# A change to a kernel

A Trainium2 kernel in raw Bass. Each change is traced through the code before it is run; then its result is given, and at the end why.

## The inputs

From the reference program:

~~~python
kernel_name = 'mk_dlrm_tower_d1_rec_r8_e5a876'
~~~

The reference program's inputs, by name, type and shape:

~~~text
dense_ctx: float32 [512, 16]
ids: int32 [512, 40]
tbl_0: float32 [1000, 16]
tbl_1: float32 [12500, 16]
tbl_2: float32 [125000, 16]
tbl_3: float32 [125000, 16]
tbl_4: float32 [1250, 16]
tbl_5: float32 [125000, 16]
tbl_6: float32 [12500, 16]
tbl_7: float32 [1000, 16]
tbl_8: float32 [125000, 16]
tbl_9: float32 [12500, 16]
tbl_10: float32 [1000, 16]
tbl_11: float32 [12500, 16]
tbl_12: float32 [125000, 16]
tbl_13: float32 [12500, 16]
tbl_14: float32 [1000, 16]
tbl_15: float32 [1250, 16]
tbl_16: float32 [1250, 16]
tbl_17: float32 [1250, 16]
tbl_18: float32 [125000, 16]
tbl_19: float32 [1250, 16]
tbl_20: float32 [12500, 16]
tbl_21: float32 [1000, 16]
tbl_22: float32 [12500, 16]
tbl_23: float32 [12500, 16]
tbl_24: float32 [1250, 16]
tbl_25: float32 [125000, 16]
tbl_26: float32 [12500, 16]
tbl_27: float32 [125000, 16]
tbl_28: float32 [12500, 16]
tbl_29: float32 [125000, 16]
tbl_30: float32 [1000, 16]
tbl_31: float32 [1000, 16]
tbl_32: float32 [1250, 16]
tbl_33: float32 [1250, 16]
tbl_34: float32 [1000, 16]
tbl_35: float32 [125000, 16]
tbl_36: float32 [125000, 16]
tbl_37: float32 [1250, 16]
tbl_38: float32 [1250, 16]
tbl_39: float32 [125000, 16]
W_top1: float32 [400, 512]
b_top1: float32 [512]
W_top2: float32 [512, 256]
b_top2: float32 [256]
W_top3: float32 [256, 1]
L0_rec_k0: float32 [128, 40, 40]
L0_rec_k1: float32 [128, 128, 40]
L0_rec_k2: float32 [128, 128, 40]
~~~

## The kernel

This version passes the check below. Parts that the changes do not touch are left out, as marked.

~~~python
from contextlib import ExitStack
import concourse.bass as bass
from concourse import mybir
B, M, D, H = 512, 40, 16, 128
P = 128
BT = B // P
KB = P // D
NK = P // KB
DG = 4
GROUPS = NK // DG
COLS = DG * P
GB = DG * KB
SH = 3
LOW = 64
ROWS = SH * M
NPAIR = (M // 2 + 1) // SH
MB = COLS // H
NB = M // MB
NQ = DG * NB
READERS = ("VSVSVSVSVS", "VSVSSVSVSS")
OWNER = "".join(READERS[j % 2] for j in range(DG))
RANK = [OWNER[:q].count(OWNER[q]) for q in range(NQ)]
V_AT = [OWNER[:NB * j].count("V") for j in range(DG + 1)]
S_AT = [OWNER[:NB * j].count("S") for j in range(DG + 1)]
ADD_AT = [S_AT[j] - j for j in range(DG + 1)]
NV, NS, NADD = V_AT[DG], S_AT[DG], ADD_AT[DG]
SECOND_Q = (1, 4, 8, 11, 15, 18, 22)
PROD_Q = tuple(q + 1 for q in SECOND_Q)
HIGH_Q = tuple(q + 3 for q in SECOND_Q)
LOW_Q = tuple(q + 4 for q in SECOND_Q)
PAIR_Q = tuple(q + 8 for q in SECOND_Q)
HR = 3
X0_COLS_Q = (28, 29, 31, 32)
X0_OUT_Q = (29, 31, 33, 35)
SR = next(r for r in range(8, NADD + 1) if NADD % r == 0)
REDUCE_Q = 5
GATHER_AT = (0, 10, 22, 34, M)
GW = KB * M + KB
F1, F2 = 512, 256
ND = 16
O1, O2 = F1 // P, F2 // P
F32 = mybir.dt.float32
F32R = mybir.dt.float32r
I32 = mybir.dt.int32
ALU = mybir.AluOpType
ACT = mybir.ActivationFunctionType
AX = mybir.AxisListType
def build(nc, ids, tables, dense_t, k0a, k0b, k1, k2, w1, w1d, b1, w2, b2, w3, ident_in, mask_in, select_in, out):
    with ExitStack() as ctx:
        def sb(name, shape, dt=F32):
            return ctx.enter_context(nc.sbuf_tensor(name, shape, dt))
        def sem(name):
            return ctx.enter_context(nc.semaphore(name))
# ... lines 54 to 59 left out
        w1_sb = sb("w1_sb", [P, 3, F1])
# ... lines 61 to 67 left out
        emb = sb("emb", [P, M * D])
        x0_g = sb("x0_g", [P, NK, M])
        x0_rep = sb("x0_rep", [ROWS, COLS])
        x0_and_dense = sb("x0_and_dense", [LOW + ND, P * D])
# ... lines 72 to 77 left out
        x1_hi = sb("x1_hi", [H, COLS], F32R)
        x1_lo = sb("x1_lo", [H, COLS], F32R)
        z0_sb = sb("z0_sb", [H, P])
        scaled = sb("scaled", [P, SR, COLS])
        sums = sb("sums", [P, DG, 2 * MB, H])
        x2_k = sb("x2_k", [P, DG, H])
        blocks = sb("blocks", [P, 2, DG, GW])
        gram = sb("gram", [H, NK, GW])
        z1_sb = sb("z1_sb", [H, P])
        z2_sb = sb("z2_sb", [H, P])
        h1_sb = sb("h1_sb", [P, O1, P])
        h2_sb = sb("h2_sb", [P, O2, P])
        y_sb = sb("y_sb", [1, P])
# ... lines 91 to 97 left out
        ps = [ctx.enter_context(nc.psum_tensor(n, [P, COLS], F32))
              for n in ("ps_yv0", "ps_yv1", "ps_ys0", "ps_ys1", "ps_s0", "ps_s1", "ps_x1", "ps_tail")]
        ps_yv, ps_ys, ps_s, ps_x1, ps_tail = ps[0:2], ps[2:4], ps[4:6], ps[6], ps[7]
# ... lines 101 to 131 left out
        x2_ready = sem("x2_ready")
        x0g_full = sem("x0g_full")
        x0g_ready = sem("x0g_ready")
        blocks_in = sem("blocks_in")
        gram_full = sem("gram_full")
        gram_ready = sem("gram_ready")
        z0_ready = sem("z0_ready")
        z1_ready = sem("z1_ready")
        z2_full = sem("z2_full")
        z2_ready = sem("z2_ready")
        dense_in = sem("dense_in")
        h1_full = sem("h1_full")
        h1_ready = sem("h1_ready")
        h2_full = sem("h2_full")
        h2_ready = sem("h2_ready")
        y_full = sem("y_full")
        y_ready = sem("y_ready")
        y_stored = sem("y_stored")
        emb_v = emb[:].rearrange("p (m d) -> p m d", d=D)
# ... lines 151 to 155 left out
        def _(sp):
            for dst, src in ((ident, ident_in), (mask, mask_in)):
                sp.dma_start(dst[:], src).then_inc(small_in, 16)
            for dst, src in ((pairs, k0a), (pairs_b, k0b), (select_stage, select_in)):
                sp.dma_start(dst, src).then_inc(small_in, 16)
            sp.dma_start(k1_stage, k1).then_inc(k1_in, 16)
            for dst, src in ((k2_sb, k2), (w1_sb, w1), (w2_sb, w2), (w3_sb, w3),
                             (b1_sb, b1), (b2_sb, b2)):
                sp.dma_start(dst[:], src).then_inc(late_in, 16)
            sp.dma_start(w1d_sb, w1d).then_inc(late_in, 16)
            def lay_blocks(g, dq):
                sp.wait_ge(x0g_ready, g + 1)
                sp.nop(nofuse=True)
                if isinstance(g, int) and g < 2:
                    sp.wait_ge(blocks_init, 1)
                else:
                    sp.wait_ge(gram_full, (g - 1) * DG)
                    sp.nop(nofuse=True)
                xv = x0_g[:, dq * DG:(dq + 1) * DG, :]
                for i in range(KB):
                    rows = slice(i, P, KB)
                    sp.dma_start(blocks[rows, dq % 2, :, i * M:(i + 1) * M], xv[rows]).then_inc(blocks_in, 16)
            def load_dense(t):
                sp.dma_start(dense_sb, dense_t[:, bass.ds(t * P, P)]).then_inc(dense_in, 16)
            def store_y(t):
                sp.wait_ge(y_ready, t + 1)
                sp.nop(nofuse=True)
                sp.dma_start(out_v[bass.ds(t, 1), :], y_sb[:]).then_inc(y_stored, 16)
                sp.wait_ge(y_stored, 16 * (t + 1))
                sp.nop(nofuse=True)
            def iteration(bt, tail, more):
                for dq in range(GROUPS):
                    if more or dq < GROUPS - 1:
                        lay_blocks(bt * GROUPS + dq + 1, (dq + 1) % GROUPS)
                    if tail and dq == 1:
                        store_y(bt - 1)
                        load_dense(bt)
            load_dense(0)
            lay_blocks(0, 0)
            iteration(0, False, True)
            with sp.Fori(1, BT - 1) as bt:
                iteration(bt, True, True)
            iteration(BT - 1, True, False)
            store_y(BT - 1)
        @block.tensor
        def _(pe):
            def x0_columns(t, c):
                if c == 0:
                    pe.wait_ge(gathered, (t + 1) * M * 16)
                    pe.nop(nofuse=True)
                    if not (isinstance(t, int) and t == 0):
                        pe.wait_ge(prod_ready, t * GROUPS * NPAIR)
                        pe.nop(nofuse=True)
                elif c >= 2:
                    pe.wait_ge(x0t_ready, t * GROUPS + c - 1)
                    pe.nop(nofuse=True)
                for i in range(D // GROUPS):
                    ins = pe.transpose(ps_s[c % 2][0:M, i * P:(i + 1) * P], emb_v[:, :, c * (D // GROUPS) + i],
                                       ident[:])
                ins.then_inc(x0_full, 1)
            def first_fields(L):
                if not (isinstance(L, int) and L == 0):
                    pe.wait_ge(prod_ready, L * NPAIR)
                pe.wait_ge(x0l_ready, L + 1)
                pe.matmul(ps_s[0][0:ROWS, :], select[:, 0:ROWS], x0_split[:],
                          start=True, stop=True).then_inc(rep_full, 1)
            def second_fields(L, t):
                if t == 1:
                    pe.wait_ge(rep_ready, L + 1)
                elif t > 1:
                    pe.wait_ge(prod_ready, L * NPAIR + t - 1)
                pe.matmul(ps_s[(t + 1) % 2][0:ROWS, :], select[:, (t + 1) * ROWS:(t + 2) * ROWS], x0_split[:],
                          start=True, stop=True).then_inc(shift_full, 1)
            def pair_matmul(L, t):
                if t == 0:
                    pe.wait_ge(x1_ready, L)
                pe.wait_ge(prodl_ready, L * NPAIR + t + 1)
                ks = slice(t * H, (t + 1) * H)
                pe.matmul(ps_x1[:], pairs_hi[:, ks], prod_hi[:, t % HR, :], start=(t == 0), stop=False)
                pe.matmul(ps_x1[:], pairs_lo[:, ks], prod_hi[:, t % HR, :], start=False, stop=False)
                pe.matmul(ps_x1[:], pairs_hi[:, ks], prod_lo[:, t % HR, :],
                          start=False, stop=(t == NPAIR - 1)).then_inc(pair_mm, 1)
            def bank(g, q):
                j, n, e = q // NB, q % NB, RANK[q]
                if n == 0:
                    pe.wait_ge(x1l_ready, g * DG + j + 1)
                if not (isinstance(g, int) and g == 0 and e < 2):
                    if OWNER[q] == "V":
                        pe.wait_ge(mac_done, (g * NV + e - 1) * MB)
                    else:
                        pe.wait_ge(scaled_ready, g * NS + e - 1)
                y, full = (ps_yv, yv_full) if OWNER[q] == "V" else (ps_ys, ys_full)
                hi, lo = x1_hi[:, j * P:(j + 1) * P], x1_lo[:, j * P:(j + 1) * P]
                ks = slice(n * COLS, (n + 1) * COLS)
                pe.matmul(y[e % 2][:], hi, k1_hi[:, ks], start=True, stop=False)
                pe.matmul(y[e % 2][:], hi, k1_lo[:, ks], start=False, stop=False)
                pe.matmul(y[e % 2][:], lo, k1_hi[:, ks], start=False, stop=True).then_inc(full, 1)
            def gram_block(g, dq, j):
                n = g * DG + j
                pe.wait_ge(x2_ready, n + 1)
                if j == 0:
                    pe.wait_ge(blocks_in, 16 * KB * (g + 1))
                if not (isinstance(g, int) and g == 0 and j == 0):
                    pe.wait_ge(gram_ready, n)
                pe.matmul(ps_tail[:, 0:GW], x2_k[:, j, :], blocks[:, dq % 2, j, :],
                          start=True, stop=True).then_inc(gram_full, 1)
            def x0_blocks(g, t, dq):
                if dq == 0:
                    pe.wait_ge(x0t_ready, (t + 1) * GROUPS)
                    pe.nop(nofuse=True)
                for j in range(DG):
                    k = dq * DG + j
                    ins = pe.transpose(ps_tail[:, j * M:(j + 1) * M], x0_t[:, k * P:(k + 1) * P], ident[0:M, 0:M])
                ins.then_inc(x0g_full, 1)
            def layer2(t, m0, m1):
                if m0 == 0:
                    pe.wait_ge(gram_ready, (t + 1) * NK)
                for m in range(m0, m1):
                    ins = pe.matmul(ps_tail[:, 0:P].rearrange("o (k b) -> o k b", k=NK), k2_sb[:, m * H:(m + 1) * H],
                                    gram_v[:, :, :, m], start=(m == 0), stop=(m == M - 1))
                if m1 == M:
                    ins.then_inc(z2_full, 1)
            def mlp1(t, o):
                if o == 0:
                    pe.wait_ge(z2_ready, t + 1)
                    pe.wait_ge(z1_ready, t + 1)
                    pe.wait_ge(z0_ready, (t + 1) * GROUPS)
                    pe.wait_ge(dense_in, 16 * (t + 1))
                dst = ps_tail[:, o * P:(o + 1) * P]
                fs = slice(o * P, (o + 1) * P)
                pe.matmul(dst, w1_sb[:, 0, fs], z0_sb[:], start=True, stop=False)
                pe.matmul(dst, w1_sb[:, 1, fs], z1_sb[:], start=False, stop=False)
                pe.matmul(dst, w1d_sb[:, fs], dense_sb, start=False, stop=False)
                ins = pe.matmul(dst, w1_sb[:, 2, fs], z2_sb[:], start=False, stop=True)
                if o == O1 - 1:
                    ins.then_inc(h1_full, 1)
            def mlp2(t, o):
                if o == 0:
                    pe.wait_ge(h1_ready, t + 1)
                for i in range(O1):
                    ins = pe.matmul(ps_tail[:, o * P:(o + 1) * P], w2_sb[:, i, o * P:(o + 1) * P],
                                    h1_sb[:, i, :], start=(i == 0), stop=(i == O1 - 1))
                if o == O2 - 1:
                    ins.then_inc(h2_full, 1)
            def mlp3(t):
                pe.wait_ge(h2_ready, t + 1)
                for i in range(O2):
                    ins = pe.matmul(ps_tail[0:1, 0:P], w3_sb[:, i:i + 1], h2_sb[:, i, :],
                                    start=(i == 0), stop=(i == O2 - 1))
                ins.then_inc(y_full, 1)
            def iteration(bt, tail, more):
                for dq in range(GROUPS):
                    g = bt * GROUPS + dq
                    L = g + 1
                    ahead = more or dq < GROUPS - 1
                    busy = tail and dq == 0
                    for q in range(NQ):
                        bank(g, q)
                        if ahead and q == 0:
                            first_fields(L)
                        if ahead and q in SECOND_Q:
                            second_fields(L, SECOND_Q.index(q))
                        if ahead and q in PAIR_Q:
                            pair_matmul(L, PAIR_Q.index(q))
                        if more and dq == GROUPS - 2 and q in X0_COLS_Q:
                            x0_columns(bt + 1, X0_COLS_Q.index(q))
                        if q == (7 if busy else 10) and not (isinstance(g, int) and g == 0):
                            gram_block(g - 1, (dq - 1) % GROUPS, DG - 1)
                        if busy and 10 <= q < 20:
                            layer2(bt - 1, (q - 10) * M // 10, (q - 9) * M // 10)
                        if q == (28 if busy else 20):
                            if busy:
                                pe.wait_ge(h1_ready, bt)
                            elif tail and dq == 1:
                                pe.wait_ge(y_ready, bt)
                            elif isinstance(g, int) and g == 0:
                                pe.wait_ge(x0g_ready, 1)
                            gram_block(g, dq, 0)
                        if busy and 22 <= q < 22 + O1:
                            mlp1(bt - 1, q - 22)
                        if tail and dq == 1 and q in (13, 14):
                            if q == 13:
                                pe.wait_ge(gram_ready, g * DG)
                            mlp2(bt - 1, q - 13)
                        if tail and dq == 1 and q == 17:
                            mlp3(bt - 1)
                        if ahead and q == (31 if busy else 25):
                            pe.wait_ge(gram_ready, g * DG + 1)
                            pe.nop(nofuse=True)
                            x0_blocks(L, bt + (dq + 1) // GROUPS, (dq + 1) % GROUPS)
                        if q == (34 if busy else 30):
                            if ahead:
                                pe.wait_ge(x0g_ready, g + 2)
                            gram_block(g, dq, 1)
                        if q == 38:
                            gram_block(g, dq, 2)
            pe.wait_ge(small_in, 16 * 5)
            for c in range(GROUPS):
                x0_columns(0, c)
# ... lines 355 to 363 left out
            pe.wait_ge(k1l_ready, 1)
            iteration(0, False, True)
            pe.wait_ge(late_in, 16 * 7)
            with pe.Fori(1, BT - 1) as bt:
                iteration(bt, True, True)
            iteration(BT - 1, True, False)
            t = BT - 1
            gram_block(BT * GROUPS - 1, GROUPS - 1, DG - 1)
            layer2(t, 0, M)
            for o in range(O1):
                mlp1(t, o)
            for o in range(O2):
                mlp2(t, o)
            mlp3(t)
        @block.vector
        def _(dve):
            def macs(g, dq, q):
                j, n, e = q // NB, q % NB, RANK[q]
                dve.wait_ge(yv_full, g * NV + e + 1)
                for i in range(MB):
                    acc = sums[:, j, i, :]
                    y = ps_yv[e % 2][:, i * H:(i + 1) * H]
                    s = x0_g[:, dq * DG + j, n * MB + i:n * MB + i + 1]
                    if e == V_AT[j]:
                        ins = dve.tensor_scalar(acc, y, s, None, ALU.mult)
                    else:
                        dve.wait_ge(mac_done, (g * NV + e - 1) * MB + i + 1)
                        ins = dve.scalar_tensor_tensor(out=acc, in0=y, scalar=s, in1=acc, op0=ALU.mult, op1=ALU.add)
                    ins.then_inc(mac_done, 1)
            def reduce_x2(g, j):
                dve.wait_ge(mac_done, (g * NV + V_AT[j + 1]) * MB)
                dve.wait_ge(pool_added, g * NADD + ADD_AT[j + 1])
                if not (isinstance(g, int) and g == 0):
                    dve.wait_ge(gram_full, (g - 1) * DG + j + 1)
                dve.tensor_reduce(x2_k[:, j, :], sums[:, j].rearrange("p s o -> p o s"),
                                  AX.X, ALU.add).then_inc(x2_ready, 1)
            def product(L, t):
                dve.wait_ge(shift_full, L * NPAIR + t + 1)
                if t == 0:
                    dve.wait_ge(rep_ready, L + 1)
                if t < 2:
                    dve.wait_ge(prodl_ready, L * NPAIR)
                else:
                    dve.wait_ge(prodl_ready, L * NPAIR + t - 1)
                dve.tensor_tensor(prod[:, t % 2, :], ps_s[(t + 1) % 2][0:ROWS, :], x0_rep[:],
                                  ALU.mult).then_inc(prod_ready, 1)
            def product_low(L, t):
                n = L * NPAIR + t
                dve.wait_ge(prodh_ready, n + 1)
                dve.tensor_tensor(prod_lo[:, t % HR, :], prod[:, t % 2, :], prod_hi[:, t % HR, :].bitcast(F32),
                                  ALU.subtract).then_inc(prodl_ready, 1)
            def x0_low(L, dq):
                dve.wait_ge(x0h_ready, L + 1)
                dve.tensor_tensor(x0_split[LOW:LOW + M, :], x0_t[:, dq * COLS:(dq + 1) * COLS],
                                  x0_split[0:M, :].bitcast(F32), ALU.subtract).then_inc(x0l_ready, 1)
            def x1_low(L, j0, j1):
                dve.wait_ge(x1h_ready, L * DG + j1)
                cs = slice(j0 * P, j1 * P)
                dve.tensor_tensor(x1_lo[:, cs], x1_sb[:, cs], x1_hi[:, cs].bitcast(F32),
                                  ALU.subtract).then_inc(x1l_ready, j1 - j0)
            def z0_sum(bt, g, dq):
                dve.wait_ge(x1_ready, g + 1)
                if dq == 0 and not (isinstance(bt, int) and bt == 0):
                    dve.wait_ge(h1_full, bt)
                dve.tensor_reduce(z0_sb[:, dq * GB:(dq + 1) * GB].rearrange("h (k b) -> h k b", k=DG),
                                  x1_sb[:].rearrange("h (k d b) -> h k b d", k=DG, d=D),
                                  AX.X, ALU.add).then_inc(z0_ready, 1)
            def iteration(bt, more):
                for dq in range(GROUPS):
                    g = bt * GROUPS + dq
                    L = g + 1
                    ahead = more or dq < GROUPS - 1
                    dve.wait_ge(x0g_ready, g + 1)
                    for q in range(NQ):
                        if OWNER[q] == "V":
                            macs(g, dq, q)
                        if q == 2:
                            x1_low(g, DG - 1, DG)
                        if ahead and q in PROD_Q:
                            product(L, PROD_Q.index(q))
                        if ahead and q in LOW_Q:
                            product_low(L, LOW_Q.index(q))
                        if q % NB == REDUCE_Q and q > NB:
                            reduce_x2(g, q // NB - 1)
                        if q == REDUCE_Q and not (isinstance(g, int) and g == 0):
                            reduce_x2(g - 1, DG - 1)
                        if q == 30:
                            z0_sum(bt, g, dq)
                        if q == 36 and ahead:
                            x1_low(L, 0, DG - 1)
                        if q == (38 if dq == GROUPS - 2 else 34) and (more or dq < GROUPS - 2):
                            x0_low(L + 1, (dq + 2) % GROUPS)
            dve.memset(x0_split[:].bitcast(F32), 0.0).then_inc(split_zeroed, 1)
            dve.memset(blocks[:], 0.0).then_inc(blocks_zeroed, 1)
            dve.wait_ge(small_in, 16 * 5)
            dve.tensor_tensor(pairs, pairs, pairs_b, ALU.add).then_inc(pairs_ready, 1)
            dve.wait_ge(blocks_zeroed, 1)
            dve.tensor_copy(blocks[:].rearrange("p a j w -> p (a j) w")[:, :, KB * M:GW],
                            mask[:].unsqueeze(1).to_broadcast([P, 2 * DG, KB])).then_inc(blocks_init, 1)
            dve.wait_ge(k1h_ready, 1)
            dve.tensor_tensor(k1_lo[:], k1_stage, k1_hi[:].bitcast(F32), ALU.subtract).then_inc(k1l_ready, 1)
# ... lines 465 to 473 left out
            x1_low(0, 0, DG - 1)
            iteration(0, True)
            with dve.Fori(1, BT - 1) as bt:
                iteration(bt, True)
            iteration(BT - 1, False)
            reduce_x2(BT * GROUPS - 1, DG - 1)
        @block.scalar
        def _(act):
            def scale_bank(g, dq, q):
                j, n, e = q // NB, q % NB, RANK[q]
                act.wait_ge(ys_full, g * NS + e + 1)
                first = e == S_AT[j]
                if first:
                    dst = sums[:, j, MB:2 * MB, :].rearrange("p s o -> p (s o)")
                    if not (isinstance(g, int) and g == 0):
                        act.wait_ge(x2_ready, (g - 1) * DG + j + 1)
                else:
                    add = ADD_AT[j] + e - S_AT[j] - 1
                    dst = scaled[:, add % SR, :]
                    if not (isinstance(g, int) and g == 0 and add < SR):
                        act.wait_ge(pool_added, g * NADD + add - SR + 1)
                for i in range(MB):
                    ins = act.activation(dst[:, i * H:(i + 1) * H], ps_ys[e % 2][:, i * H:(i + 1) * H], ACT.Copy,
                                         scale=x0_g[:, dq * DG + j, n * MB + i:n * MB + i + 1])
                ins.then_inc(scaled_ready, 1)
            def x0_out(t, c):
                act.wait_ge(x0_full, t * GROUPS + c + 1)
                if c == 0 and not (isinstance(t, int) and t == 0):
                    act.wait_ge(x0g_full, t * GROUPS)
                    act.wait_ge(x0l_ready, t * GROUPS)
                n = D // GROUPS
                act.activation(x0t_v[:, c * n:(c + 1) * n], ps_s[c % 2][0:M, :].rearrange("m (d k b) -> m d k b", d=n, k=NK),
                               ACT.Copy).then_inc(x0t_ready, 1)
            def x0_high(L, t, dq):
                act.wait_ge(x0t_ready, (t + 1) * GROUPS)
                if not (isinstance(L, int) and L == 0):
                    act.wait_ge(shift_full, L * NPAIR)
                act.activation(x0_split[0:M, :], x0_t[:, dq * COLS:(dq + 1) * COLS], ACT.Copy).then_inc(x0h_ready, 1)
            def x0g_out(g, dq):
                act.wait_ge(x0g_full, g + 1)
                if not (isinstance(g, int) and g < GROUPS):
                    act.wait_ge(mac_done, (g - GROUPS + 1) * NV * MB)
                    act.wait_ge(scaled_ready, (g - GROUPS + 1) * NS)
                    act.wait_ge(blocks_in, (g - GROUPS + 1) * KB * 16)
                act.activation(x0_g[:, dq * DG:(dq + 1) * DG, :].rearrange("p k m -> p (k m)"), ps_tail[:, 0:DG * M],
                               ACT.Copy).then_inc(x0g_ready, 1)
            def replicas_out(L):
                act.wait_ge(rep_full, L + 1)
                act.wait_ge(prod_ready, L * NPAIR)
                act.activation(x0_rep[:], ps_s[0][0:ROWS, :], ACT.Copy).then_inc(rep_ready, 1)
            def product_high(L, t):
                n = L * NPAIR + t
                act.wait_ge(prod_ready, n + 1)
                if t < HR:
                    act.wait_ge(pair_mm, L * NPAIR)
                else:
                    act.wait_ge(pair_mm, n - HR + 1)
                act.activation(prod_hi[:, t % HR, :], prod[:, t % 2, :], ACT.Copy).then_inc(prodh_ready, 1)
            def x1_out(L):
                act.wait_ge(pair_mm, (L + 1) * NPAIR)
                act.wait_ge(z0_ready, L)
                act.wait_ge(x1l_ready, L * DG)
                act.activation(x1_sb[:], ps_x1[:], ACT.Copy).then_inc(x1_ready, 1)
            def x1_high(L, j0, j1):
                act.wait_ge(x1_ready, L + 1)
                if not (isinstance(L, int) and L == 0):
                    act.wait_ge(ys_full, (L - 1) * NS + S_AT[j1])
                cs = slice(j0 * P, j1 * P)
                act.activation(x1_hi[:, cs], x1_sb[:, cs], ACT.Copy).then_inc(x1h_ready, j1 - j0)
            def gram_out(g, dq, j):
                act.wait_ge(gram_full, g * DG + j + 1)
                act.activation(gram[:, dq * DG + j, :], ps_tail[:, 0:GW], ACT.Copy).then_inc(gram_ready, 1)
            def z1_out(t):
                act.wait_ge(gram_ready, (t + 1) * NK)
                act.activation(z1_sb[:].rearrange("h (k b) -> h k b", k=NK), gram[:, :, KB * M:GW],
                               ACT.Copy).then_inc(z1_ready, 1)
            def z2_out(t):
                act.wait_ge(z2_full, t + 1)
                act.activation(z2_sb[:], ps_tail[:, 0:P], ACT.Copy).then_inc(z2_ready, 1)
            def relu(t, full, ready, dst, bias, n):
                act.wait_ge(full, t + 1)
                for o in range(n):
                    ins = act.activation(dst[:, o, :], ps_tail[:, o * P:(o + 1) * P], ACT.Relu, bias=bias[:, o:o + 1])
                ins.then_inc(ready, 1)
            def y_out(t):
                act.wait_ge(y_full, t + 1)
                act.activation(y_sb[:], ps_tail[0:1, 0:P], ACT.Copy).then_inc(y_ready, 1)
            def iteration(bt, tail, more):
                for dq in range(GROUPS):
                    g = bt * GROUPS + dq
                    L = g + 1
                    ahead = more or dq < GROUPS - 1
                    act.wait_ge(x0g_ready, g + 1)
                    busy = tail and dq == 0
                    for q in range(NQ):
                        if OWNER[q] == "S":
                            scale_bank(g, dq, q)
                        if q == 1:
                            x1_high(g, DG - 1, DG)
                            if ahead:
                                replicas_out(L)
                        if ahead and q in HIGH_Q:
                            product_high(L, HIGH_Q.index(q))
                        if q == (9 if busy else 13) and not (isinstance(g, int) and g == 0):
                            gram_out(g - 1, (dq - 1) % GROUPS, DG - 1)
                        if busy and q == 11:
                            z1_out(bt - 1)
                        if busy and q == 21:
                            z2_out(bt - 1)
                        if q == (30 if busy else 23):
                            gram_out(g, dq, 0)
                        if busy and q == 27:
                            relu(bt - 1, h1_full, h1_ready, h1_sb, b1_sb, O1)
                        if tail and dq == 1 and q == 16:
                            relu(bt - 1, h2_full, h2_ready, h2_sb, b2_sb, O2)
                        if tail and dq == 1 and q == 19:
                            y_out(bt - 1)
                        if ahead and q == (33 if busy else 27):
                            x0g_out(L, (dq + 1) % GROUPS)
                        if q == (36 if busy else 32):
                            gram_out(g, dq, 1)
                        if q == 39:
                            gram_out(g, dq, 2)
                        if more and dq == GROUPS - 2 and q in X0_OUT_Q:
                            x0_out(bt + 1, X0_OUT_Q.index(q))
                        if q == 33 and ahead:
                            x1_out(L)
                            x1_high(L, 0, DG - 1)
                        if q == (37 if dq == GROUPS - 2 else 31) and (more or dq < GROUPS - 2):
                            x0_high(L + 1, bt + (dq + 2) // GROUPS, (dq + 2) % GROUPS)
            act.wait_ge(small_in, 16 * 5)
            act.activation(select[:], select_stage, ACT.Copy).then_inc(halves_ready, 1)
            act.wait_ge(pairs_ready, 1)
            act.activation(pairs_hi[:], pairs, ACT.Copy).then_inc(halves_ready, 1)
            act.wait_ge(k1_in, 16)
            act.activation(k1_hi[:], k1_stage, ACT.Copy).then_inc(k1h_ready, 1)
            for c in range(GROUPS):
                x0_out(0, c)
            act.wait_ge(split_zeroed, 1)
            x0_high(0, 0, 0)
            x0g_out(0, 0)
            replicas_out(0)
            for t in range(NPAIR):
                product_high(0, t)
# ... lines 618 to 621 left out
            act.wait_ge(late_in, 16 * 7)
            iteration(0, False, True)
            with act.Fori(1, BT - 1) as bt:
                iteration(bt, True, True)
            iteration(BT - 1, True, False)
            t = BT - 1
            gram_out(BT * GROUPS - 1, GROUPS - 1, DG - 1)
            z1_out(t)
            z2_out(t)
            relu(t, h1_full, h1_ready, h1_sb, b1_sb, O1)
            relu(t, h2_full, h2_ready, h2_sb, b2_sb, O2)
            y_out(t)
        @block.gpsimd
        def _(pool):
            def gathers(t, f0, f1):
                for f in range(f0, f1):
                    pool.indirect_dma_start(emb[:, f * D:(f + 1) * D], None, tables[f],
                                            bass.IndirectOffsetOnAxis(ap=idx[:, f:f + 1], axis=0)).then_inc(gathered, 16)
            def load_idx(t):
                pool.wait_ge(gathered, t * M * 16)
                pool.nop(nofuse=True)
                pool.dma_start(idx[:], ids[bass.ds(t * P, P), :]).then_inc(idx_in, 16)
            def may_gather(t):
                pool.wait_ge(idx_in, 16 * (t + 1))
                pool.nop(nofuse=True)
                pool.wait_ge(x0_full, t * GROUPS)
                pool.nop(nofuse=True)
            def group(bt, dq, fetch):
                g = bt * GROUPS + dq
                far = dq == GROUPS - 1
                f0, f1 = GATHER_AT[(dq + 1) % GROUPS], GATHER_AT[(dq + 1) % GROUPS + 1]
                at = 3 if dq == GROUPS - 2 else 6
                if fetch and far:
                    load_idx(bt + 2)
                for j in range(DG):
                    dst = sums[:, j, MB:2 * MB, :].rearrange("p s o -> p (s o)")
                    for e in range(1, S_AT[j + 1] - S_AT[j]):
                        slot = ADD_AT[j] + e - 1
                        pool.wait_ge(scaled_ready, g * NS + S_AT[j] + e + 1)
                        if e > 1:
                            pool.wait_ge(pool_added, g * NADD + slot)
                        pool.tensor_tensor(dst, dst, scaled[:, slot % SR, :],
                                           ALU.add).then_inc(pool_added, 1)
                        if fetch and far and slot == 5:
                            may_gather(bt + 2)
                        f = f0 + slot - at
                        if fetch and f0 <= f < f1:
                            gathers(bt + 2 if far else bt + 1, f, f + 1)
            pool.dma_start(idx[:], ids[0:P, :]).then_inc(idx_in, 16)
            pool.wait_ge(idx_in, 16)
            gathers(0, 0, M)
            load_idx(1)
            may_gather(1)
            gathers(1, 0, GATHER_AT[1])
            for dq in range(GROUPS - 1):
                group(0, dq, True)
            with pool.Fori(0, BT - 2) as bt:
                group(bt, GROUPS - 1, True)
                for dq in range(GROUPS - 1):
                    group(bt + 1, dq, True)
            group(BT - 2, GROUPS - 1, False)
            for dq in range(GROUPS):
                group(BT - 1, dq, False)
def select_rows(np):
    i, j = np.tile(np.arange(M), SH), np.repeat(np.arange(SH), M)
    fields = np.concatenate([(i - NPAIR * j) % M] + [(i + t) % M for t in range(NPAIR)])
    out = np.zeros((LOW + M, fields.size), np.float32)
    for at in (0, LOW):
        out[at + fields, np.arange(fields.size)] = 1.0
    return out
def kernel(**inputs):
# ... lines 693 to 697 left out
    i, j = np.tile(np.arange(M), SH), np.repeat(np.arange(SH), M)
# ... lines 699 to 705 left out
    arrays = {
# ... lines 707 to 720 left out
        "mask_in": np.tile(np.eye(KB, dtype=np.float32), (D, 1)),
# ... lines 722 to 724 left out
    def dram(name, array):
        return nc.dram_tensor(name, array.shape, mybir.dt.from_np(array.dtype), kind="ExternalInput").ap()
    args = {name: dram(name, array) for name, array in arrays.items()}
    tabs = [dram(name, array) for name, array in tables.items()]
    out = nc.dram_tensor("out", [B, 1], F32, kind="ExternalOutput").ap()
# ... lines 730 to 733 left out
~~~

## The check

Each version is built for the chip and then run in the instruction-level simulator with its race detector on. The run must end, and the outputs must be finite and agree with the reference within bounds. A version can fail by a data race, a semaphore race, a deadlock, NaN or inf, wrong values, a read of memory that it has not written, or a refusal by the build. The simulator fills memory that was never written with NaN and refuses most reads of bytes that still belong to an earlier tile.

## Change 1, to the kernel above

~~~diff
--- before.py
+++ after.py
@@ -30,6 +30,12 @@
 LOW_Q = tuple(q + 4 for q in SECOND_Q)
 PAIR_Q = tuple(q + 8 for q in SECOND_Q)
 HR = 3
+X0_BLOCKS_Q = (2, 33, 1, 18)
+GRAM_Q = ((), (), (5, 9, 13, 17, 21, 25, 30, 35), (2, 6, 10, 14, 22, 29, 37))
+FIRST_K = (0, 0, 0, len(GRAM_Q[2]))
+LAST_GRAM_Q = 9
+LAYER2_Q, LAYER2_STEPS = 12, 24
+MLP1_Q, MLP2_Q, MLP3_Q = (3, 5, 7, 9), (15, 17), 23
 X0_COLS_Q = (28, 29, 31, 32)
 X0_OUT_Q = (29, 31, 33, 35)
 SR = next(r for r in range(8, NADD + 1) if NADD % r == 0)
@@ -78,9 +84,10 @@
         x1_hi = sb("x1_hi", [H, COLS], F32R)
         x1_lo = sb("x1_lo", [H, COLS], F32R)
         z0_sb = sb("z0_sb", [H, P])
+        z0_mlp = sb("z0_mlp", [H, P])
         scaled = sb("scaled", [P, SR, COLS])
         sums = sb("sums", [P, DG, 2 * MB, H])
-        x2_k = sb("x2_k", [P, DG, H])
+        x2_k = sb("x2_k", [P, NK, H])
         blocks = sb("blocks", [P, 2, DG, GW])
         gram = sb("gram", [H, NK, GW])
         z1_sb = sb("z1_sb", [H, P])
@@ -136,6 +143,7 @@
         gram_full = sem("gram_full")
         gram_ready = sem("gram_ready")
         z0_ready = sem("z0_ready")
+        z0_copied = sem("z0_copied")
         z1_ready = sem("z1_ready")
         z2_full = sem("z2_full")
         z2_ready = sem("z2_ready")
@@ -183,19 +191,17 @@
                 sp.dma_start(out_v[bass.ds(t, 1), :], y_sb[:]).then_inc(y_stored, 16)
                 sp.wait_ge(y_stored, 16 * (t + 1))
                 sp.nop(nofuse=True)
-            def iteration(bt, tail, more):
-                for dq in range(GROUPS):
-                    if more or dq < GROUPS - 1:
-                        lay_blocks(bt * GROUPS + dq + 1, (dq + 1) % GROUPS)
-                    if tail and dq == 1:
-                        store_y(bt - 1)
-                        load_dense(bt)
-            load_dense(0)
-            lay_blocks(0, 0)
-            iteration(0, False, True)
-            with sp.Fori(1, BT - 1) as bt:
-                iteration(bt, True, True)
-            iteration(BT - 1, True, False)
+            def iteration(bt, tail):
+                lay_blocks(bt * GROUPS, 0)
+                lay_blocks(bt * GROUPS + 1, 1)
+                if tail:
+                    store_y(bt - 1)
+                load_dense(bt)
+                lay_blocks(bt * GROUPS + 2, 2)
+                lay_blocks(bt * GROUPS + 3, 3)
+            iteration(0, False)
+            with sp.Fori(1, BT) as bt:
+                iteration(bt, True)
             store_y(BT - 1)
         @block.tensor
         def _(pe):
@@ -250,14 +256,14 @@
                 pe.matmul(y[e % 2][:], hi, k1_hi[:, ks], start=True, stop=False)
                 pe.matmul(y[e % 2][:], hi, k1_lo[:, ks], start=False, stop=False)
                 pe.matmul(y[e % 2][:], lo, k1_hi[:, ks], start=False, stop=True).then_inc(full, 1)
-            def gram_block(g, dq, j):
-                n = g * DG + j
+            def gram_block(t, k):
+                n = t * NK + k
                 pe.wait_ge(x2_ready, n + 1)
-                if j == 0:
-                    pe.wait_ge(blocks_in, 16 * KB * (g + 1))
-                if not (isinstance(g, int) and g == 0 and j == 0):
+                if k % DG == 0:
+                    pe.wait_ge(blocks_in, 16 * KB * (t * GROUPS + k // DG + 1))
+                if not (isinstance(n, int) and n == 0):
                     pe.wait_ge(gram_ready, n)
-                pe.matmul(ps_tail[:, 0:GW], x2_k[:, j, :], blocks[:, dq % 2, j, :],
+                pe.matmul(ps_tail[:, 0:GW], x2_k[:, k, :], blocks[:, k // DG % 2, k % DG, :],
                           start=True, stop=True).then_inc(gram_full, 1)
             def x0_blocks(g, t, dq):
                 if dq == 0:
@@ -279,11 +285,11 @@
                 if o == 0:
                     pe.wait_ge(z2_ready, t + 1)
                     pe.wait_ge(z1_ready, t + 1)
-                    pe.wait_ge(z0_ready, (t + 1) * GROUPS)
+                    pe.wait_ge(z0_copied, t + 1)
                     pe.wait_ge(dense_in, 16 * (t + 1))
                 dst = ps_tail[:, o * P:(o + 1) * P]
                 fs = slice(o * P, (o + 1) * P)
-                pe.matmul(dst, w1_sb[:, 0, fs], z0_sb[:], start=True, stop=False)
+                pe.matmul(dst, w1_sb[:, 0, fs], z0_mlp[:], start=True, stop=False)
                 pe.matmul(dst, w1_sb[:, 1, fs], z1_sb[:], start=False, stop=False)
                 pe.matmul(dst, w1d_sb[:, fs], dense_sb, start=False, stop=False)
                 ins = pe.matmul(dst, w1_sb[:, 2, fs], z2_sb[:], start=False, stop=True)
@@ -308,7 +314,6 @@
                     g = bt * GROUPS + dq
                     L = g + 1
                     ahead = more or dq < GROUPS - 1
-                    busy = tail and dq == 0
                     for q in range(NQ):
                         bank(g, q)
                         if ahead and q == 0:
@@ -319,36 +324,40 @@
                             pair_matmul(L, PAIR_Q.index(q))
                         if more and dq == GROUPS - 2 and q in X0_COLS_Q:
                             x0_columns(bt + 1, X0_COLS_Q.index(q))
-                        if q == (7 if busy else 10) and not (isinstance(g, int) and g == 0):
-                            gram_block(g - 1, (dq - 1) % GROUPS, DG - 1)
-                        if busy and 10 <= q < 20:
-                            layer2(bt - 1, (q - 10) * M // 10, (q - 9) * M // 10)
-                        if q == (28 if busy else 20):
-                            if busy:
-                                pe.wait_ge(h1_ready, bt)
-                            elif tail and dq == 1:
-                                pe.wait_ge(y_ready, bt)
-                            elif isinstance(g, int) and g == 0:
-                                pe.wait_ge(x0g_ready, 1)
-                            gram_block(g, dq, 0)
-                        if busy and 22 <= q < 22 + O1:
-                            mlp1(bt - 1, q - 22)
-                        if tail and dq == 1 and q in (13, 14):
-                            if q == 13:
-                                pe.wait_ge(gram_ready, g * DG)
-                            mlp2(bt - 1, q - 13)
-                        if tail and dq == 1 and q == 17:
-                            mlp3(bt - 1)
-                        if ahead and q == (31 if busy else 25):
-                            pe.wait_ge(gram_ready, g * DG + 1)
+                        if ahead and q == X0_BLOCKS_Q[dq]:
+                            if dq == 0:
+                                if tail:
+                                    pe.wait_ge(gram_ready, bt * NK - 1)
+                                else:
+                                    pe.wait_ge(x0g_ready, 1)
+                            elif dq == 1:
+                                if tail:
+                                    pe.wait_ge(y_ready, bt)
+                                else:
+                                    pe.wait_ge(x0g_ready, g + 1)
+                            elif dq == 2:
+                                pe.wait_ge(x0g_ready, g + 1)
+                            else:
+                                pe.wait_ge(gram_ready, bt * NK + GRAM_Q[dq].index(q) if q in GRAM_Q[dq] else
+                                           bt * NK + FIRST_K[dq] + sum(p < q for p in GRAM_Q[dq]))
                             pe.nop(nofuse=True)
                             x0_blocks(L, bt + (dq + 1) // GROUPS, (dq + 1) % GROUPS)
-                        if q == (34 if busy else 30):
-                            if ahead:
+                        if tail and dq == 0 and q == LAST_GRAM_Q:
+                            pe.wait_ge(x0g_ready, g + 2)
+                            gram_block(bt - 1, NK - 1)
+                        if q in GRAM_Q[dq]:
+                            if dq == 2 and q == GRAM_Q[dq][0] or ahead and dq == 3 and q == min(p for p in GRAM_Q[dq] if p > X0_BLOCKS_Q[dq]):
                                 pe.wait_ge(x0g_ready, g + 2)
-                            gram_block(g, dq, 1)
-                        if q == 38:
-                            gram_block(g, dq, 2)
+                            gram_block(bt, FIRST_K[dq] + GRAM_Q[dq].index(q))
+                        if tail and dq == 0 and 0 <= q - LAYER2_Q < LAYER2_STEPS:
+                            a = q - LAYER2_Q
+                            layer2(bt - 1, a * M // LAYER2_STEPS, (a + 1) * M // LAYER2_STEPS)
+                        if tail and dq == 1 and q in MLP1_Q:
+                            mlp1(bt - 1, MLP1_Q.index(q))
+                        if tail and dq == 1 and q in MLP2_Q:
+                            mlp2(bt - 1, MLP2_Q.index(q))
+                        if tail and dq == 1 and q == MLP3_Q:
+                            mlp3(bt - 1)
             pe.wait_ge(small_in, 16 * 5)
             for c in range(GROUPS):
                 x0_columns(0, c)
@@ -368,7 +377,7 @@
                 iteration(bt, True, True)
             iteration(BT - 1, True, False)
             t = BT - 1
-            gram_block(BT * GROUPS - 1, GROUPS - 1, DG - 1)
+            gram_block(t, NK - 1)
             layer2(t, 0, M)
             for o in range(O1):
                 mlp1(t, o)
@@ -390,12 +399,13 @@
                         dve.wait_ge(mac_done, (g * NV + e - 1) * MB + i + 1)
                         ins = dve.scalar_tensor_tensor(out=acc, in0=y, scalar=s, in1=acc, op0=ALU.mult, op1=ALU.add)
                     ins.then_inc(mac_done, 1)
-            def reduce_x2(g, j):
+            def reduce_x2(g, k):
+                j = k % DG
                 dve.wait_ge(mac_done, (g * NV + V_AT[j + 1]) * MB)
                 dve.wait_ge(pool_added, g * NADD + ADD_AT[j + 1])
-                if not (isinstance(g, int) and g == 0):
-                    dve.wait_ge(gram_full, (g - 1) * DG + j + 1)
-                dve.tensor_reduce(x2_k[:, j, :], sums[:, j].rearrange("p s o -> p o s"),
+                if not (isinstance(g, int) and g < GROUPS):
+                    dve.wait_ge(gram_full, (g - GROUPS) * DG + j + 1)
+                dve.tensor_reduce(x2_k[:, k, :], sums[:, j].rearrange("p s o -> p o s"),
                                   AX.X, ALU.add).then_inc(x2_ready, 1)
             def product(L, t):
                 dve.wait_ge(shift_full, L * NPAIR + t + 1)
@@ -424,7 +434,7 @@
             def z0_sum(bt, g, dq):
                 dve.wait_ge(x1_ready, g + 1)
                 if dq == 0 and not (isinstance(bt, int) and bt == 0):
-                    dve.wait_ge(h1_full, bt)
+                    dve.wait_ge(z0_copied, bt)
                 dve.tensor_reduce(z0_sb[:, dq * GB:(dq + 1) * GB].rearrange("h (k b) -> h k b", k=DG),
                                   x1_sb[:].rearrange("h (k d b) -> h k b d", k=DG, d=D),
                                   AX.X, ALU.add).then_inc(z0_ready, 1)
@@ -444,9 +454,9 @@
                         if ahead and q in LOW_Q:
                             product_low(L, LOW_Q.index(q))
                         if q % NB == REDUCE_Q and q > NB:
-                            reduce_x2(g, q // NB - 1)
+                            reduce_x2(g, dq * DG + q // NB - 1)
                         if q == REDUCE_Q and not (isinstance(g, int) and g == 0):
-                            reduce_x2(g - 1, DG - 1)
+                            reduce_x2(g - 1, (dq * DG - 1) % NK)
                         if q == 30:
                             z0_sum(bt, g, dq)
                         if q == 36 and ahead:
@@ -476,7 +486,7 @@
             with dve.Fori(1, BT - 1) as bt:
                 iteration(bt, True)
             iteration(BT - 1, False)
-            reduce_x2(BT * GROUPS - 1, DG - 1)
+            reduce_x2(BT * GROUPS - 1, NK - 1)
         @block.scalar
         def _(act):
             def scale_bank(g, dq, q):
@@ -540,9 +550,14 @@
                     act.wait_ge(ys_full, (L - 1) * NS + S_AT[j1])
                 cs = slice(j0 * P, j1 * P)
                 act.activation(x1_hi[:, cs], x1_sb[:, cs], ACT.Copy).then_inc(x1h_ready, j1 - j0)
-            def gram_out(g, dq, j):
-                act.wait_ge(gram_full, g * DG + j + 1)
-                act.activation(gram[:, dq * DG + j, :], ps_tail[:, 0:GW], ACT.Copy).then_inc(gram_ready, 1)
+            def gram_out(t, k):
+                act.wait_ge(gram_full, t * NK + k + 1)
+                act.activation(gram[:, k, :], ps_tail[:, 0:GW], ACT.Copy).then_inc(gram_ready, 1)
+            def z0_out(t):
+                act.wait_ge(z0_ready, (t + 1) * GROUPS)
+                if not (isinstance(t, int) and t == 0):
+                    act.wait_ge(h1_full, t)
+                act.activation(z0_mlp[:], z0_sb[:], ACT.Copy).then_inc(z0_copied, 1)
             def z1_out(t):
                 act.wait_ge(gram_ready, (t + 1) * NK)
                 act.activation(z1_sb[:].rearrange("h (k b) -> h k b", k=NK), gram[:, :, KB * M:GW],
@@ -564,7 +579,6 @@
                     L = g + 1
                     ahead = more or dq < GROUPS - 1
                     act.wait_ge(x0g_ready, g + 1)
-                    busy = tail and dq == 0
                     for q in range(NQ):
                         if OWNER[q] == "S":
                             scale_bank(g, dq, q)
@@ -574,26 +588,23 @@
                                 replicas_out(L)
                         if ahead and q in HIGH_Q:
                             product_high(L, HIGH_Q.index(q))
-                        if q == (9 if busy else 13) and not (isinstance(g, int) and g == 0):
-                            gram_out(g - 1, (dq - 1) % GROUPS, DG - 1)
-                        if busy and q == 11:
+                        if ahead and q == X0_BLOCKS_Q[dq] + 2:
+                            x0g_out(L, (dq + 1) % GROUPS)
+                        if q - 2 in GRAM_Q[dq]:
+                            gram_out(bt, FIRST_K[dq] + GRAM_Q[dq].index(q - 2))
+                        if dq == GROUPS - 1 and q == 34:
+                            z0_out(bt)
+                        if tail and dq == 0 and q == LAST_GRAM_Q + 2:
+                            gram_out(bt - 1, NK - 1)
                             z1_out(bt - 1)
-                        if busy and q == 21:
+                        if tail and dq == 0 and q == LAYER2_Q + LAYER2_STEPS + 1:
                             z2_out(bt - 1)
-                        if q == (30 if busy else 23):
-                            gram_out(g, dq, 0)
-                        if busy and q == 27:
+                        if tail and dq == 1 and q == MLP1_Q[-1] + 2:
                             relu(bt - 1, h1_full, h1_ready, h1_sb, b1_sb, O1)
-                        if tail and dq == 1 and q == 16:
+                        if tail and dq == 1 and q == MLP2_Q[-1] + 2:
                             relu(bt - 1, h2_full, h2_ready, h2_sb, b2_sb, O2)
-                        if tail and dq == 1 and q == 19:
+                        if tail and dq == 1 and q == MLP3_Q + 2:
                             y_out(bt - 1)
-                        if ahead and q == (33 if busy else 27):
-                            x0g_out(L, (dq + 1) % GROUPS)
-                        if q == (36 if busy else 32):
-                            gram_out(g, dq, 1)
-                        if q == 39:
-                            gram_out(g, dq, 2)
                         if more and dq == GROUPS - 2 and q in X0_OUT_Q:
                             x0_out(bt + 1, X0_OUT_Q.index(q))
                         if q == 33 and ahead:
@@ -625,7 +636,7 @@
                 iteration(bt, True, True)
             iteration(BT - 1, True, False)
             t = BT - 1
-            gram_out(BT * GROUPS - 1, GROUPS - 1, DG - 1)
+            gram_out(t, NK - 1)
             z1_out(t)
             z2_out(t)
             relu(t, h1_full, h1_ready, h1_sb, b1_sb, O1)
~~~

### Trace

1. Hunks in order.
- Constants: `X0_BLOCKS_Q`, `GRAM_Q`, `FIRST_K`, `LAST_GRAM_Q`, and the layer2/mlp slots move all `ps_tail` work.
- Buffers: `z0_mlp` [128,128] is added; `x2_k` grows from DG to NK slots.
- Semaphore: `z0_copied`.
- SP: `lay_blocks` and `load_dense` are reordered per tile; the loop is `Fori(1, BT)`.
- PE: `gram_block(t, k)`, mlp1 reads `z0_mlp`, and waits before `x0_blocks` are replaced.
- DVE: `reduce_x2(g, k)`; `z0_sum` waits `z0_copied`.
- ACT: `gram_out(t, k)`, the new `z0_out`, and new positions.

2. Constants. BT=4, KB=8, NK=16, DG=4, GROUPS=4, NPAIR=7, NB=10, NQ=40, NS=22, NV=18, NADD=18, SR=9. `GRAM_Q[2]` has 8 entries (k=0..7 in dq 2). `GRAM_Q[3]` has 7 (k=8..14 in dq 3). k=15 runs at dq 0, q=9 of the next tile, or in the epilogue. All 16 blocks are covered in order.

3. Space. `z0_mlp` adds 512 B and `x2_k` goes from 2048 to 8192 B, so growth is 6656 B per partition. The total cannot be formed because several declarations are left out, and the growth is small.

4. `ps_tail` sharing. Can a new user overwrite data not yet evacuated?
- dq 0, q=2 (tail): `gram_ready >= bt*NK-1` means k=14 has been copied out. The preceding x0 block went at dq 3 q=18, and the gram at q=22 waited `x0g_ready g+2`.
- dq 0, q=9: waits `x0g_ready g+2`, then k=15. layer2 at q=12 waits `gram_ready (t+1)*NK`; its 24 steps end at q=35 with m1=40.
- dq 1: mlp1 waits `z2_ready`, mlp2 `h1_ready`, mlp3 `h2_ready`; `x0_blocks` at q=33 waits `y_ready bt`.
- dq 2: q=1 waits `x0g_ready g+1`, the q=33 copy; gram at q=5 waits `x0g_ready g+2`.
- dq 3: q=18 is not in `GRAM_Q[3]`; the wait is bt*16 + 8 + 4 = bt*16+12, so k=8..11 (q=2,6,10,14) are out. Correct.
Every handover carries a wait.

5. Does PE/ACT order deadlock? ACT copies gram at q+2, and PE's next gram is at least 4 slots later. `x0g_out` runs at q=4, 35, 3, 20; the PE waits on it come at q=9, next q=1, 5, 22. `z2_out` at dq 0 q=37 precedes mlp1 at dq 1 q=3. relu at 11, relu at 19 and y at 25 precede 15, 23 and 33. No cycle appears here.

6. SP liveness. lay 2 waits `gram_full >= 4`, reached at dq 2 q=17, and k=8 needs it at dq 3 q=2. lay 3 waits 8 (q=35), needed at dq 3 q=22. lay 4 waits 12 (dq 3 q=14) and `x0g_ready 5` (q=20). lay 5 waits 16 (next dq 0 q=9). `store_y(bt-1)` follows lay bt*4+1 and needs y at dq 1 q=25; lay bt*4+2 is not needed until dq 3. SP does not block for ever. `load_dense(bt)` follows `store_y(bt-1)`, hence mlp1(bt-1), so `dense_in` stays one transfer at a time.

7. z0. `z0_out(bt)` at dq 3 q=34 waits `z0_ready (t+1)*4`, whose last increment is `z0_sum` at DVE q=30. It waits `h1_full t` before overwriting `z0_mlp`. `z0_sum` at dq 0 waits `z0_copied bt`. mlp1 waits `z0_copied t+1`. RAW and WAR both hold.

8. `x2_k`. `reduce_x2(g, k)` waits `gram_full >= (g-4)*DG+j+1`, the previous tile's block k. For g=4, j=0 that is 1. The moved call uses `(dq*DG-1) % NK`: 15 for dq=0, 3 for dq=1. `x2_ready` counts are unchanged, so `scale_bank`'s wait `(g-1)*DG+j+1` still protects `sums`. Values line up.

9. Removed waits. The old PE code had, before `x0_blocks(L)`:
`pe.wait_ge(gram_ready, g * DG + 1)`
That implied `gram_block(g, dq, 0)` had run, and it waits `blocks_in >= 16*KB*(g+1)`. So `x0g_ready >= g+2`, the condition at which SP issues lay g+1, used to imply that all of lay g had landed. Only one group of eight DMAs was ever counting on `blocks_in`. Does any new wait replace that?

10. First trips. lay 0: `x0g_ready >= 1`, `blocks_init >= 1`, eight DMAs into `blocks[rows, 0, ...]`, each `.then_inc(blocks_in, 16)`. lay 1: `x0g_ready >= 2`, and because g<2 again only `blocks_init >= 1`, then eight DMAs into half 1 on the same semaphore. `x0g_ready` 2 comes from `x0g_out(1, 1)`, fed by `x0_blocks(1)` at dq 0 q=2, whose guard is now `pe.wait_ge(x0g_ready, 1)`. For g<GROUPS `x0g_out` skips its `blocks_in` wait. Nothing in this chain waits on `blocks_in`, so lay 1 may be in flight with lay 0.

11. The consumer: `gram_block(0, 0)` in dq 2 q=5 does `pe.wait_ge(blocks_in, 128)`. By then up to 256 increments can have been issued, from two unordered groups. Could another path order them, such as `x2_ready >= 1` or `x0g_ready >= 4`? The former comes from DVE reductions and the latter from ACT copies for g=0..3; neither waits on blocks_in. SP itself does not wait on its own DMAs there.
Do same-queue DMAs complete in order? The Trainium skill's DMA page says completion is not FIFO per issuing engine, and describes exactly two in-flight DMAs sharing a semaphore letting an earlier wait pass early. So 128 can be met by a mix of lay 0 and lay 1 increments, leaving part of half 0 unlanded.

12. Middle trip. lay 2 waits `gram_full >= 4`, whose k=0..3 only waited for 128. Nothing proves lay 1 complete, so the wait for 256 at k=4 can likewise mix with lay 2's increments. For lay 5 in tile 1, `gram_full >= 16` only covers waits through 4*128, so lay 4 can still be open. The pattern recurs.

13. Weighing. In real time lay 0 has long finished before dq 2, so the numbers would be right and no hang follows. But nothing ordered makes the 128 unambiguous, and a detector works from order. An unordered read of `blocks` by the matmul is the data-race face of the same fault; the ambiguous wait is met first. The remaining doubt is whether the detector treats one queue's DMAs as ordered. The forecast is a semaphore race on `blocks_in`.

Verdict before the run: it fails with a semaphore race (chance of passing: 16 in 100).

### Result

The version failed with a semaphore race.

~~~text
SemaphoreRace: PE (I-753) waits for semaphore $134 blocks_in >= 128, which can be met by SP (I-68) (incremented it to 16), SP (I-69) (incremented it to 32), SP (I-70) (incremented it to 48), SP (I-71) (incremented it to 64), SP (I-72) (incremented it to 80), SP (I-73) (incremented it to 96), SP (I-74) (incremented it to 112), SP (I-75) (incremented it to 128) and also by SP (I-79) (incremented it to 144), SP (I-80) (incremented it to 160), SP (I-81) (incremented it to 176), SP (I-82) (incremented it to 192), SP (I-83) (incremented it to 208), SP (I-84) (incremented it to 224), SP (I-85) (incremented it to 240), SP (I-86) (incremented it to 256): on hardware the wait may pass after either.
~~~

## Trying a fix

Steps 9 to 13 found this: the wait `blocks_in >= 128` (I-753) can count group 0 (I-68 to I-75) or group 1 (I-79 to I-86). Waiting in `lay_blocks` for all earlier groups before issuing the next cures every trip, without moving the PE work back.

~~~diff
--- before.py
+++ after.py
@@ -180,4 +180,6 @@
                     sp.wait_ge(gram_full, (g - 1) * DG)
                     sp.nop(nofuse=True)
+                sp.wait_ge(blocks_in, 16 * KB * g)
+                sp.nop(nofuse=True)
                 xv = x0_g[:, dq * DG:(dq + 1) * DG, :]
                 for i in range(KB):
~~~

Group g+1 is issued only after all 128 * (g+1) increments of groups 0 to g, so its increments follow those counted by `gram_block` and `x0g_out`. SP waits only on transfers it has already issued, which adds no cycle; group 0 waits for zero. Space is unchanged. The recounted `ps_tail`, `x2_k`, `z0_mlp`, dense and `y_sb` handovers hold. The remaining risk is a second fault behind the first, perhaps at left-out lines. Chance of passing: 89 in 100.

The patched version passed the check.

The pass confirms that the `blocks_in` race is gone and that no second fault shows in the check; the patched version was not run on a chip. It cures the fault: each of the three thresholds in use (PE, ACT and the new SP wait) is complete before a later group's increments can start. The price is that groups in opposite halves of `blocks` can no longer overlap, though they go to disjoint bytes.

## Why change 1 failed

Among DMA increments on one semaphore, one that a wait did not count is safe only when it is ordered after that wait or after the increments that the wait counted. One queue gives neither order: by the Trainium skill's DMA page, completion is not FIFO per issuing engine, and two in-flight DMAs on one semaphore can let a wait pass with data missing.

In the passing kernel, `gram_block(g, dq, 0)` and its `blocks_in` wait came before the next `x0_blocks(L)`. After change 1 `x0_blocks(1)` runs in dq 0 and the first `blocks_in` wait comes in dq 2, so group 1 can be issued while group 0 is still in flight.

On a chip `blocks` could therefore be read stale too; the long gap before dq 2 may make it rare.

The trace in hindsight. Steps 9 to 11 decided it, and they hold: the lost ordering through `gram_ready`, eight DMAs per group, and a wait for 128 with values up to 256 possible.

Step 3 leaves the total open because of left-out lines; the build accepted the version, which settles that it fits. The result settles step 13's doubt for this wait: the increments of the two groups, issued on one queue, are not taken as ordered. "In real time lay 0 has long finished" is a guess. The recurrence in step 12 follows from the code and was not shown by a run; the patched version closes it, since SP waits for 128 * g before each group g.

To carry over. When a change moves consumers of DMA'd buffers later or replaces a wait, check whether the old wait also kept only one DMA group in flight on a shared counting semaphore, and whether each threshold can now be met by a later group's increments.
